# A change to a kernel

A Trainium2 kernel in raw Bass. Each change is traced through the code before it is run; then its result is given, and at the end why.

## The inputs

The reference program's inputs, by name, type and shape:

~~~text
L0_attn_hidden_states: float32 [4, 256, 512]
L0_attn_Wqkv: float32 [512, 544]
L0_attn_Wo: float32 [512, 512]
L0_ffn_qweight_gu: uint32 [64, 2752]
L0_ffn_qzeros_gu: uint32 [4, 344]
L0_ffn_scales_gu: float32 [4, 2752]
L0_ffn_g_idx_gu: int32 [512]
L0_ffn_qweight_down: uint32 [172, 512]
L0_ffn_qzeros_down: uint32 [10, 64]
L0_ffn_scales_down: float32 [10, 512]
L0_ffn_g_idx_down: int32 [1376]
~~~

## The kernel

This version passes the check below. Parts that the changes do not touch are left out, as marked.

~~~python
from contextlib import ExitStack
import numpy as np
import concourse.bass as bass
from concourse import mybir
F32 = mybir.dt.float32
F32R = mybir.dt.float32r
BF16 = mybir.dt.bfloat16
I32 = mybir.dt.int32
U32 = mybir.dt.uint32
ALU = mybir.AluOpType
ACT = mybir.ActivationFunctionType
AX_X = mybir.AxisListType.X
P = 128
EPS = 1e-5
def alibi_slopes(n):
    cp2 = 2 ** int(np.floor(np.log2(n)))
    base = 2.0 ** (-2.0 ** (-(np.log2(cp2) - 3)))
    return [float(np.float32(v)) for v in base ** np.arange(1, n + 1, dtype=np.float64)]
class Steps:
    def __init__(self, eng, sem, base=0):
        self.eng, self.sem, self.base, self.n = eng, sem, base, 0
    def did(self, ins):
        ins.then_inc(self.sem, 1)
        self.n += 1
    def wait(self):
        self.eng.wait_ge(self.sem, self.base + self.n)
def macaron_block(nc, x_in, w_qkv, w_o, qw_gu, qz_gu, sc_gu, gi_gu, qw_d, qz_d, sc_d, gi_d, out):
    B, S, D = x_in.shape
    T = B * S
    HD = (w_qkv.shape[1] - D) // 2
    NH = D // HD
    F = qw_d.shape[0] * 8
    G_GU, G_D = sc_gu.shape[0], sc_d.shape[0]
    TT = T // P
    KT = D // P
    NJ = (F + P - 1) // P
    HALF = 4 * P
    NHALF = T // HALF
    JA = 3
    FA, FB = JA * P, F - JA * P
    NG = NH // 4
    SLOPES = alibi_slopes(NH)
    RC = 2 * F + D
    KC = D + F
    EARLY = 2 * P
    assert (D, HD, S, TT % 4, NHALF) == (512, 16, 2 * P, 0, 2)
    def jw(j):
        return min(P, F - j * P)
    x_tiles = x_in.rearrange("b (t p) d -> (b t) p d", p=P)
    out_tiles = out.rearrange("b (t p) d -> (b t) p d", p=P)
    spill = nc.dram_tensor("gate_up_tail", (P, 2 * KT * 2 * FB), F32, kind="Internal").ap()
    at = [(nc.sbuf_base + 31) // 32 * 32]
    def place(name, shape, dt, size):
        t = nc.alloc_sbuf_tensor_at(name, shape, dt, offset=at[0])
        n = int(np.prod(shape[1:])) * size
        at[0] += (n + 31) // 32 * 32
        return t
# ... lines 58 to 95 left out
    wqkv = place("wqkv", [P, KT, D + 9 * HD], F32, 4)
    wo = place("wo", [P, KT, D], F32, 4)
    xa = place("xa", [P, KT, S], F32, 4)
# ... lines 99 to 101 left out
    at_t = place("at_t", [P, 2, KT, S], F32, 4)
# ... lines 103 to 111 left out
    with ctx:
        bank = [ctx.enter_context(nc.psum_tensor(f"bank{n}", [P, 512], F32)) for n in range(8)]
        acc = bank[0:4]
        gate_ps, up_ps, z_ps, s_ps = bank[4], bank[5], bank[6], bank[7]
        def sem(name):
            return ctx.enter_context(nc.semaphore(name))
# ... lines 118 to 146 left out
        xt_lo = sem("xt_lo_ready")
# ... lines 148 to 157 left out
        a_kv = sem("kv_projected")
        a_q = sem("q_projected")
        a_qhi = sem("q_hi_ready")
        a_qlo = sem("q_lo_ready")
        a_khi = sem("k_hi_padded")
        a_klo = sem("k_lo_padded")
        a_vp = sem("v_padded")
# ... lines 165 to 169 left out
        a_ptc = sem("exp_t_copied")
        a_pv = sem("pv_done")
        a_norm = sem("attn_normed")
        a_y = sem("attn_projected")
        a_x = sem("attn_x_updated")
        stored = sem("out_stored")
        block = ctx.enter_context(nc.Block())
        NC = 3 * NJ
        LAST = NG * B - 1
        early_gu = slice(0, EARLY)
        strips = vp[:, :, :, :].rearrange("p b k (h n) -> p b k h n", n=P + HD)
        def tile_no(kind, s, t):
            return {"ffn": 4 * s + t + (8 if s >= 2 else 0), "attn": 8 + 2 * s + t}[kind]
        def w_gu(part, kt, gu, j):
            if j < JA:
                return w_a[:, part, kt, gu, j * P:(j + 1) * P]
            return w_b[:, part, kt, gu, (j - JA) * P:(j - JA) * P + jw(j)]
        def dq_dst(part, c):
            j, kind = divmod(c, 3)
            if kind == 2:
                return w_d[0:jw(j), part, j, :]
            if j < JA:
                return w_a[:, part, 2 * kind:2 * kind + 2, :, j * P:(j + 1) * P]
            return w_b[:, part, 2 * kind:2 * kind + 2, :, (j - JA) * P:(j - JA) * P + jw(j)]
        def chunk_of(buf, c):
            j, kind = divmod(c, 3)
            if kind == 2:
                return buf[0:jw(j), 0:D]
            return buf[:, 0:4 * jw(j)].rearrange("p (k g n) -> p k g n", k=2, g=2)
        def gu_cols(t, cols):
            return t[:, 0:2 * F].rearrange("p (g n) -> p g n", g=2)[:, :, cols]
        @block.sync
        def _(sp):
# ... lines 203 to 217 left out
            for t in range(4):
                sp.dma_start(x[:, t, :], x_tiles[t]).then_inc(x_in_s[t], 16)
            sp.dma_start(gint[:, D:KC], bass.AP(gi_d.tensor, 0, [[0, P], [1, F]])).then_inc(gi_in, 16)
            for c in range(3):
                load_raw(c)
            for t in range(4, TT):
                sp.dma_start(x[:, t, :], x_tiles[t]).then_inc(x_in_s[4], 16)
            for c in range(3, NC):
                load_raw(c)
            sp.wait_ge(w_lo, NC)
            qkv_rows = w_qkv.rearrange("(k p) n -> p k n", p=P)
            sp.dma_start(wqkv[:, :, 0:D], qkv_rows[:, :, 0:D]).then_inc(aw_in, 16)
            sp.dma_start(wqkv[:, :, D + 8 * HD:D + 9 * HD], qkv_rows[:, :, D + HD:D + 2 * HD])\
                .then_inc(aw_in, 16)
            for k in range(KT):
                src = qkv_rows[:, k, D:D + HD].unsqueeze(1).to_broadcast([P, 8, HD])
                sp.dma_start(wqkv[:, k, D:D + 8 * HD].rearrange("p (c n) -> p c n", c=8), src)\
                    .then_inc(aw_in, 16)
            sp.dma_start(wo[:, :, :], w_o.rearrange("(k p) n -> p k n", p=P)).then_inc(aw_in, 16)
            tail = w_b[:, :, :, :, :].bitcast(F32).rearrange("p a k g n -> p (a k g n)")
            sp.dma_start(spill, tail).then_inc(spilled, 16)
            sp.wait_ge(spilled, 16)
            sp.wait_ge(a_pv, LAST + 1)
            sp.wait_ge(a_norm, 2 * (LAST + 1))
            sp.dma_start(tail, spill).then_inc(refilled, 16)
            sp.wait_ge(refilled, 16)
            for t in range(TT):
                sp.wait_ge(x_upd, TT + t + 1)
                sp.dma_start(out_tiles[t], x[:, t, :]).then_inc(stored, 16)
            sp.wait_ge(stored, 16 * TT)
        @block.gpsimd
        def _(pool):
# ... lines 250 to 269 left out
            st.wait()
            st.did(nc.gpsimd.tensor_tensor(gi, gf.bitcast(I32), gi, ALU.add))
            st.wait()
            st.did(nc.gpsimd.tensor_scalar(gf, gi, float(G_D - 1), 0.0, ALU.min, ALU.max))
# ... lines 274 to 283 left out
            for b in range(2):
                nc.gpsimd.memset(strips[:, b, :, :, 64:64 + HD], 1.0).then_inc(vp_set, 1)
        @block.scalar
        def _(act):
            act.dma_start(gint[:, 0:D], bass.AP(gi_gu.tensor, 0, [[0, P], [1, D]])).then_inc(gi_in, 16)
            act.wait_ge(zeroed, 1)
            act.dma_start(zraw[96:96 + G_GU, 0:F // 4], qz_gu).then_inc(z_in, 16)
# ... lines 291 to 304 left out
            nc.scalar.copy(table[96:128, 2 * F:RC], zint[96:128, 2 * F:RC]).then_inc(z_tab, 1)
            def xt_high(s, t):
                act.wait_ge(tr_ok, tile_no("ffn", s, t) + 1)
                src = bank[6 + t % 2][:, :].rearrange("p (k n) -> p k n", k=KT)
                nc.scalar.copy(xt[:, 0, :, t * P:(t + 1) * P], src).then_inc(xt_hi, 1)
            def dq_high(c):
                act.wait_ge(dq_mul, c + 1)
                nc.scalar.copy(dq_dst(0, c), chunk_of(wf[:, c % 2, :], c)).then_inc(w_hi, 1)
            def silu(s, j):
                n = NJ * s + j
                act.wait_ge(gate_ok, n + 1)
                if n >= 2:
                    act.wait_ge(h_ok, n - 1)
                nc.scalar.activation(sil[0:jw(j), n % 2, :], gate_ps[0:jw(j), :], ACT.Silu)\
                    .then_inc(sil_ok, 1)
            def h_high(s, j):
                n = NJ * s + j
                act.wait_ge(h_ok, n + 1)
                if n >= 2:
                    act.wait_ge(down_ok, n - 1)
                nc.scalar.copy(hs[0:jw(j), n % 2, 0, :], hf[0:jw(j), n % 2, :]).then_inc(h_hi, 1)
            def x_copy(b):
                for t in range(2):
                    act.wait_ge(tr_ok, tile_no("attn", b, t) + 1)
                    nc.scalar.copy(xa[:, :, t * P:(t + 1) * P],
                                   bank[6 + t][:, :].rearrange("p (k n) -> p k n", k=KT)).then_inc(a_xt, 1)
            def k_high(b):
                act.wait_ge(a_kv, b + 1)
                for h in range(4):
                    nc.scalar.activation(kp[:, b % 2, 0, h, :], bank[6][:, 0:S], ACT.Copy,
                                         scale=headmask[:, h:h + 1]).then_inc(a_khi, 1)
            def q_high(b, i):
                act.wait_ge(a_q, 2 * b + i + 1)
                for g in range(4 * i, 4 * i + 4):
                    src = bank[7 - i][64 * (g % 2):64 * (g % 2) + 64, (g // 2 % 2) * S:(g // 2 % 2 + 1) * S]
                    nc.scalar.activation(qp[0:64, b % 2, g, :], src, ACT.Copy, scale=HD ** -0.5)\
                        .then_inc(a_qhi, 1)
            def scale_rest(r):
                rows = 96 - 32 * r
                if r == 0:
                    act.wait_ge(sb_in, 48)
                else:
                    act.wait_ge(s_sub, r)
                nc.scalar.copy(gu_cols(table[0:rows, :], slice(EARLY, F)),
                               gu_cols(sraw[0:rows, :], slice(EARLY, F))).then_inc(s_conv, 1)
            for t in range(4):
                xt_high(0, t)
            nc.scalar.copy(gu_cols(table[96:128, :], slice(EARLY, F)),
                           gu_cols(zint[96:128, :], slice(EARLY, F))).then_inc(z_tab, 1)
# ... lines 354 to 365 left out
            for t in range(4):
                xt_high(1, t)
            for j in range(NJ):
                silu(1, j)
# ... lines 370 to 374 left out
            k_high(0)
            q_high(0, 0)
            q_high(0, 1)
            def exps(n):
                act.wait_ge(a_max, n + 1)
                heads, w = (4, P) if n % 3 == 0 else (2, S)
                for h in range(heads):
                    r = sc[:, n % 4, h * w:(h + 1) * w]
                    ins = nc.scalar.activation(r, r, ACT.Exp, bias=nmax[:, n % 4, h:h + 1])
                ins.then_inc(a_exp, 1)
            def exp_t(n):
                g, u = divmod(n, 3)
                act.wait_ge(a_pt, n + 1)
                heads = pt[:, g % 2, :].rearrange("p (h n) -> p h n", h=4)
                if u == 0:
                    dst, src = heads[:, :, 0:P], bank[2 + n % 2][:, :].rearrange("p (h n) -> p h n", h=4)
                else:
                    dst = heads[:, 2 * u - 2:2 * u, P:3 * P]
                    src = bank[2 + n % 2][:, :].rearrange("p (h n) -> p h n", h=2)
                nc.scalar.copy(dst, src).then_inc(a_ptc, 1)
            def between(m):
                b, g = divmod(m, NG)
                if b + 1 < B:
                    if g == 4:
                        x_copy(b + 1)
                    if g == 5:
                        k_high(b + 1)
                    if g in (6, 7):
                        q_high(b + 1, g - 6)
                elif g in (4, 6):
                    xt_high(2, g - 4)
                    xt_high(2, g - 3)
            for n in range(3):
                exps(n)
            for m in range(LAST + 1):
                for u in range(3):
                    if m < LAST:
                        exps(3 * m + 3 + u)
                    exp_t(3 * m + u)
                    if u == 0:
                        between(m)
            for j in range(NJ):
                silu(2, j)
                h_high(2, j)
            for t in range(4):
                xt_high(3, t)
            for j in range(NJ):
                silu(3, j)
                h_high(3, j)
        @block.vector
        def _(dve):
            st = Steps(dve, dve_step)
            def moments(tiles):
                for t in tiles:
                    st.did(nc.vector.bn_stats(stats[:, t % 4, :], x[:, t, :]))
                st.wait()
                for t in tiles:
                    st.did(nc.vector.bn_aggr(mv[:, t, :], stats[:, t % 4, :]))
            def rstds(half):
                a, u, y = nwt[:, 0, :], nwt[:, 1, :], rstd[:, 4 * half:4 * half + 4]
                st.wait()
                st.did(nc.vector.tensor_scalar(a, mv[:, 4 * half:4 * half + 4, 1], EPS, None, ALU.add))
                st.wait()
                st.did(nc.vector.tensor_scalar(u.bitcast(I32), a.bitcast(I32), 1, None,
                                               ALU.logical_shift_right))
                st.wait()
                st.did(nc.vector.tensor_scalar(y.bitcast(I32), u.bitcast(I32), -1.0, float(0x5f3759df),
                                               ALU.mult, ALU.add))
                for _ in range(3):
                    st.wait()
                    st.did(nc.vector.tensor_tensor(u, y, y, ALU.mult))
                    st.wait()
                    st.did(nc.vector.tensor_tensor(u, u, a, ALU.mult))
                    st.wait()
                    st.did(nc.vector.tensor_scalar(u, u, -0.5, 1.5, ALU.mult, ALU.add))
                    st.wait()
                    st.did(nc.vector.tensor_tensor(y, y, u, ALU.mult))
                st.wait()
            def xn_tile(n, tile):
                if n >= 2:
                    dve.wait_ge(tr_ok, n - 1)
                nc.vector.tensor_scalar(xn[:, n % 2, :], x[:, tile, :], mv[:, tile, 0:1],
                                        rstd[:, tile:tile + 1], ALU.subtract, ALU.mult).then_inc(xn_ok, 1)
            def xt_low(s, t):
                dve.wait_ge(xt_hi, 4 * s + t + 1)
                src = bank[6 + t % 2][:, :].rearrange("p (k n) -> p k n", k=KT)
                nc.vector.tensor_tensor(xt[:, 1, :, t * P:(t + 1) * P], src,
                                        xt[:, 0, :, t * P:(t + 1) * P].bitcast(F32), ALU.subtract)\
                    .then_inc(xt_lo, 1)
            def ffn_xn(s, t):
                xn_tile(tile_no("ffn", s, t), 4 * (s % 2) + t)
            def dequant(c):
                kind = c % 3
                dve.wait_ge(raw_in[c % 4], sum(16 if k % 3 == 2 else 64 for k in range(c % 4, c + 1, 4)))
                rows = jw(c // 3) if kind == 2 else P
                flat = raw[0:rows, c % 4, 0:(D if kind == 2 else 4 * jw(c // 3))]
                st.did(nc.vector.tensor_scalar(flat, flat, shifts[0:rows, :], 15,
                                               ALU.logical_shift_right, ALU.bitwise_and))
# ... lines 473 to 482 left out
            def h_mul(s, j):
                n = NJ * s + j
                dve.wait_ge(up_ok, n + 1)
                dve.wait_ge(sil_ok, n + 1)
                if n >= 2:
                    dve.wait_ge(h_hi, n - 1)
                nc.vector.tensor_tensor(hf[0:jw(j), n % 2, :], sil[0:jw(j), n % 2, :],
                                        up_ps[0:jw(j), :], ALU.mult).then_inc(h_ok, 1)
            def h_low(s, j):
                n = NJ * s + j
                dve.wait_ge(h_hi, n + 1)
                nc.vector.tensor_tensor(hs[0:jw(j), n % 2, 1, :], hf[0:jw(j), n % 2, :],
                                        hs[0:jw(j), n % 2, 0, :].bitcast(F32), ALU.subtract)\
                    .then_inc(h_lo, 1)
            def ffn_out(s):
                dve.wait_ge(down_ok, NJ * (s + 1))
                for t in range(4):
                    r = x[:, 4 * (s % 2) + t, :]
                    nc.vector.scalar_tensor_tensor(out=r, in0=acc[t][:, :], scalar=0.5, in1=r,
                                                   op0=ALU.mult, op1=ALU.add).then_inc(x_upd, 1)
            nc.vector.memset(gu_cols(sraw[0:96, :], early_gu), 0.0).then_inc(zeroed_a, 1)
            nc.vector.memset(sraw[0:96, 2 * F:RC], 0.0).then_inc(zeroed_a, 1)
# ... lines 505 to 523 left out
            for rows in (96, 64, 32):
                for cols in (lambda t: gu_cols(t, early_gu), lambda t: t[:, 2 * F:RC]):
                    ins = nc.vector.tensor_copy(cols(table[0:rows, :]), cols(sraw[0:rows, :]))
                    if rows == 32:
                        ins.then_inc(s_early, 1)
                    else:
                        st.did(ins)
                if rows > 32:
                    st.wait()
# ... lines 533 to 540 left out
            st.wait()
            st.did(nc.vector.tensor_tensor(gf, gf, gi, ALU.add))
            st.wait()
            st.did(nc.vector.tensor_scalar(gf, gf, float(G_GU - 1), 0.0, ALU.min, ALU.max))
# ... lines 545 to 549 left out
            rstds(0)
            ffn_xn(0, 0)
            ffn_xn(0, 1)
            for t in range(4):
                xt_low(0, t)
                if t < 2:
                    ffn_xn(0, t + 2)
            dequant(0)
            for r in range(2):
# ... lines 559 to 566 left out
            for j in range(NJ):
# ... lines 568 to 576 left out
                if j == NJ - 2:
                    moments(range(6, 8))
                    rstds(1)
                    ffn_xn(1, 0)
                    ffn_xn(1, 1)
            for t in range(4):
                xt_low(1, t)
                if t < 2:
                    ffn_xn(1, t + 2)
            ffn_out(0)
            for j in range(NJ):
# ... lines 588 to 592 left out
                if j == 3:
                    rstds(0)
                    for t in range(2):
                        xn_tile(tile_no("attn", 0, t), t)
            def k_low(b):
                if b == 0:
                    dve.wait_ge(vp_set, 2)
                dve.wait_ge(a_khi, 4 * b + 4)
                for kt in range(2):
                    v4 = bank[6][:, S + kt * HD * 4:S + (kt + 1) * HD * 4].rearrange("p (h n) -> p h n", h=4)
                    nc.vector.tensor_copy(strips[:, b % 2, kt, :, 0:HD], v4).then_inc(a_vp, 1)
                for h in range(4):
                    nc.vector.scalar_tensor_tensor(out=kp[:, b % 2, 1, h, :], in0=bank[6][:, 0:S],
                                                   scalar=headmask[:, h:h + 1],
                                                   in1=kp[:, b % 2, 0, h, :].bitcast(F32),
                                                   op0=ALU.mult, op1=ALU.subtract).then_inc(a_klo, 1)
            def q_low(b, i):
                dve.wait_ge(a_qhi, NG * b + 4 * i + 4)
                for g in range(4 * i, 4 * i + 4):
                    src = bank[7 - i][64 * (g % 2):64 * (g % 2) + 64, (g // 2 % 2) * S:(g // 2 % 2 + 1) * S]
                    nc.vector.scalar_tensor_tensor(out=qp[64:128, b % 2, g, :], in0=src, scalar=HD ** -0.5,
                                                   in1=qp[0:64, b % 2, g, :].bitcast(F32),
                                                   op0=ALU.mult, op1=ALU.subtract).then_inc(a_qlo, 1)
            def attn_out(b, t):
                dve.wait_ge(a_y, 2 * b + t + 1)
                r = x[:, 2 * b + t, :]
                nc.vector.tensor_tensor(r, bank[6 + t][:, :], r, ALU.add).then_inc(a_x, 1)
            k_low(0)
            q_low(0, 0)
            q_low(0, 1)
            ffn_out(1)
            def masked(n):
                g, u = divmod(n, 3)
                dve.wait_ge(a_s, n + 1)
                if n >= 4:
                    dve.wait_ge(a_pt, n - 3)
                heads, w = (4, P) if u == 0 else (2, S)
                d = dist[:, 0, :] if u == 0 else dist[:, 1:3, :].rearrange("p a b -> p (a b)")
                for h in range(heads):
                    slope = SLOPES[4 * (g % NG) + (h if u == 0 else 2 * u - 2 + h)]
                    ins = nc.vector.scalar_tensor_tensor(
                        out=sc[:, n % 4, h * w:(h + 1) * w], in0=d, scalar=slope,
                        in1=bank[n % 2][:, h * w:(h + 1) * w], op0=ALU.mult, op1=ALU.add)
                ins.then_inc(a_sb, 1)
                dve.wait_ge(a_sb, n + 1)
                nc.vector.tensor_reduce(nmax[:, n % 4, 0:heads],
                                        sc[:, n % 4, :].rearrange("p (h n) -> p h n", h=heads),
                                        AX_X, ALU.max, negate=True).then_inc(a_max, 1)
            def normalise(g):
                o, b = bank[4 + g % 2], g // NG
                dve.wait_ge(a_pv, g + 1)
                if g >= 1:
                    dve.wait_ge(a_norm, 2 * g)
                nc.vector.reciprocal(rden[0:64, :], o[64:128, 0:S]).then_inc(a_norm, 1)
                dve.wait_ge(a_norm, 2 * g + 1)
                r = 64 * (g % 2)
                nc.vector.tensor_tensor(at_t[r:r + 64, b % 2, g % NG // 2, :], o[0:64, 0:S], rden[0:64, :],
                                        ALU.mult).then_inc(a_norm, 1)
            def between(m):
                b, g = divmod(m, NG)
                if b >= 1 and g in (2, 3):
                    attn_out(b - 1, g - 2)
                if b + 1 < B:
                    if g == 5:
                        k_low(b + 1)
                    if g in (6, 7):
                        q_low(b + 1, g - 6)
                    if g == 2:
                        for t in range(2):
                            xn_tile(tile_no("attn", b + 1, t), 2 * b + 2 + t)
                else:
                    if g == 2:
                        ffn_xn(2, 0)
                        ffn_xn(2, 1)
                    if g in (4, 6):
                        xt_low(2, g - 4)
                        xt_low(2, g - 3)
                    if g == 4:
                        ffn_xn(2, 2)
                        ffn_xn(2, 3)
                if b == 0 and g in (1, 4):
                    if g == 1:
                        dve.wait_ge(x_upd, 8)
                    moments(range(4, 6) if g == 1 else range(6, 8))
                if (b, g) == (1, 0):
                    rstds(1)
                if (b, g) == (2, 4):
                    dve.wait_ge(a_x, 4)
                    moments(range(0, 2))
                if (b, g) == (3, 0):
                    moments(range(2, 4))
                if (b, g) == (3, 1):
                    rstds(0)
            for n in range(3):
                masked(n)
            for m in range(LAST + 1):
                for u in range(3):
                    if m < LAST:
                        masked(3 * m + 3 + u)
                    if u == 0:
                        if m >= 2:
                            normalise(m - 2)
                        between(m)
            normalise(LAST - 1)
            normalise(LAST)
            attn_out(B - 1, 0)
            attn_out(B - 1, 1)
            for j in range(NJ):
                h_mul(2, j)
                h_low(2, j)
                if j == NJ - 4:
                    dve.wait_ge(a_x, TT)
                    moments(range(4, 8))
                if j == NJ - 3:
                    rstds(1)
                    ffn_xn(3, 0)
                    ffn_xn(3, 1)
            for t in range(4):
                xt_low(3, t)
                if t < 2:
                    ffn_xn(3, t + 2)
            ffn_out(2)
            for j in range(NJ):
                h_mul(3, j)
                h_low(3, j)
            ffn_out(3)
        @block.tensor
        def _(pe):
            def transposes(n, ps):
                pe.wait_ge(xn_ok, n + 1)
                for k in range(KT):
                    ins = nc.tensor.transpose(ps[:, k * P:(k + 1) * P], xn[:, n % 2, k * P:(k + 1) * P],
                                              ident[:, :])
                ins.then_inc(tr_ok, 1)
            def ffn_transposes(s, t):
                if t >= 2:
                    pe.wait_ge(xt_lo, 4 * s + t - 1)
                transposes(tile_no("ffn", s, t), bank[6 + t % 2])
            def broadcasts(c):
                j, kind = divmod(c, 3)
                if c == 2:
                    pe.wait_ge(oh_d, 1)
# ... lines 735 to 739 left out
                for ps, lo, hi in ((z_ps, 96, 128), (s_ps, 0, 96)):
                    if kind == 2:
                        ins = nc.tensor.matmul(ps[0:jw(j), :], onehot[lo:hi, D + j * P:D + j * P + jw(j)],
                                               table[lo:hi, 2 * F:RC], start=True, stop=True)
                    else:
                        for k in range(2):
                            kt = 2 * kind + k
                            ins = nc.tensor.matmul(
                                ps[:, 2 * k * jw(j):2 * (k + 1) * jw(j)].rearrange("p (g n) -> p g n", g=2),
                                onehot[lo:hi, kt * P:(kt + 1) * P],
                                gu_cols(table[lo:hi, :], slice(j * P, j * P + jw(j))), start=True, stop=True)
                ins.then_inc(dq_bc, 1)
            PARTS = ((0, 0), (1, 0), (0, 1))
            def gate_up(s, j, gu):
                n = NJ * s + j
                if j == 0 and gu == 0:
                    pe.wait_ge(xt_hi, 4 * (s + 1))
                    pe.wait_ge(xt_lo, 4 * (s + 1))
                if s == 0 and gu == 0:
                    pe.wait_ge(w_hi, 3 * j + 2)
                    pe.wait_ge(w_lo, 3 * j + 2)
                if s == 2 and j == JA and gu == 0:
                    pe.wait_ge(refilled, 16)
                if s == 2 and j == 0:
                    pe.wait_ge(a_norm, 2 * (LAST + gu))
                if n >= 1:
                    pe.wait_ge(*((sil_ok, n) if gu == 0 else (h_ok, n)))
                ps = (gate_ps, up_ps)[gu]
                for k in range(KT):
                    for q, (a, b) in enumerate(PARTS):
                        ins = nc.tensor.matmul(ps[0:jw(j), :], w_gu(a, k, gu, j), xt[:, b, k, :],
                                               start=(k == 0 and q == 0), stop=(k == KT - 1 and q == 2))
                ins.then_inc((gate_ok, up_ok)[gu], 1)
            def down(s, j):
                n = NJ * s + j
                pe.wait_ge(h_hi, n + 1)
                pe.wait_ge(h_lo, n + 1)
                if s == 0:
                    pe.wait_ge(w_hi, 3 * j + 3)
                    pe.wait_ge(w_lo, 3 * j + 3)
                if s in (1, 3) and j == 0:
                    pe.wait_ge(x_upd, 4 * s)
                for t in range(4):
                    for q, (a, b) in enumerate(PARTS):
                        ins = nc.tensor.matmul(acc[t][:, :], hs[0:jw(j), n % 2, a, t * P:(t + 1) * P],
                                               w_d[0:jw(j), b, j, :],
                                               start=(j == 0 and q == 0), stop=(j == NJ - 1 and q == 2))
                ins.then_inc(down_ok, 1)
            def project_kv(b):
                pe.wait_ge(a_xt, 2 * b + 2)
                if b == 0:
                    pe.wait_ge(aw_in, 16 * (KT + 3))
                for k in range(KT):
                    nc.tensor.matmul(bank[6][:, 0:S], wqkv[:, k, D:D + 8 * HD], xa[:, k, :], start=(k == 0),
                                     stop=(k == KT - 1))
                for kt in range(2):
                    for k in range(KT):
                        v_cols = wqkv[:, k, D + 8 * HD:D + 9 * HD].unsqueeze(1).to_broadcast([P, 4, HD])
                        o = bank[6][:, S + kt * 4 * HD:S + (kt + 1) * 4 * HD].rearrange(
                            "p (h n) -> p h n", h=4)
                        ins = nc.tensor.matmul(o, xa[:, k, kt * P:(kt + 1) * P], v_cols,
                                               start=(k == 0), stop=(k == KT - 1))
                ins.then_inc(a_kv, 1)
            def project_q(b, i):
                if i == 1:
                    pe.wait_ge(a_klo, 4 * b + 4)
                    pe.wait_ge(a_vp, 2 * b + 2)
                for m in (2 * i, 2 * i + 1):
                    for k in range(KT):
                        ins = nc.tensor.matmul(bank[7 - i][:, (m % 2) * S:(m % 2 + 1) * S],
                                               wqkv[:, k, m * P:(m + 1) * P], xa[:, k, :],
                                               start=(k == 0), stop=(k == KT - 1))
                ins.then_inc(a_q, 1)
            def scores(n):
                g, u = divmod(n, 3)
                b = g // NG
                if n < 2:
                    pe.wait_ge(x_upd, 4 + n + 1)
                else:
                    pe.wait_ge(a_sb, n - 1)
                if u == 0:
                    pe.wait_ge(a_qlo, g + 1)
                    if g % NG == 0:
                        pe.wait_ge(a_klo, 4 * b + 4)
                for part in range(2):
                    if u == 0:
                        q, k = qp[:, b % 2, g % NG, 0:P], kp[:, b % 2, part, :, 0:P]
                    else:
                        q, k = qp[:, b % 2, g % NG, P:S], kp[:, b % 2, part, 2 * u - 2:2 * u, :]
                    ins = nc.tensor.matmul(bank[n % 2][:, :].rearrange("p (h n) -> p h n", h=k.shape[1]),
                                           q, k, start=(part == 0), stop=(part == 1))
                ins.then_inc(a_s, 1)
            def exp_transposes(n):
                pe.wait_ge(a_exp, n + 1)
                if n >= 2:
                    pe.wait_ge(a_ptc, n - 1)
                for i in range(4):
                    ins = nc.tensor.transpose(bank[2 + n % 2][:, i * P:(i + 1) * P],
                                              sc[:, n % 4, i * P:(i + 1) * P], ident[:, :])
                ins.then_inc(a_pt, 1)
            def weighted_values(g):
                pe.wait_ge(a_ptc, 3 * g + 3)
                b = g // NG
                if g % NG == 0:
                    pe.wait_ge(a_vp, 2 * b + 2)
                if g >= 2:
                    pe.wait_ge(a_norm, 2 * (g - 1))
                o = bank[4 + g % 2]
                for h in range(4):
                    e = 3 * P * h
                    nc.tensor.matmul(o[:, 0:S], vp[:, b % 2, 0, h * P:(h + 1) * P], pt[:, g % 2, e:e + S],
                                     start=(h == 0), stop=False, skip_group_check=True)
                    ins = nc.tensor.matmul(o[:, P:S], vp[:, b % 2, 1, h * P:(h + 1) * P],
                                           pt[:, g % 2, e + S:e + S + P], start=False, stop=(h == 3),
                                           skip_group_check=True)
                ins.then_inc(a_pv, 1)
            def project_out(b, t):
                pe.wait_ge(a_norm, 2 * NG * (b + 1))
                for k in range(KT):
                    ins = nc.tensor.matmul(bank[6 + t][:, :], at_t[:, b % 2, k, t * P:(t + 1) * P],
                                           wo[:, k, :], start=(k == 0), stop=(k == KT - 1))
                ins.then_inc(a_y, 1)
            def extra(m):
                b, g = divmod(m, NG)
                if b >= 1 and g in (1, 2):
                    project_out(b - 1, g - 1)
                if b + 1 < B:
                    if g == 3:
                        for t in range(2):
                            if b >= 1:
                                pe.wait_ge(a_x, 2 * b)
                            transposes(tile_no("attn", b + 1, t), bank[6 + t])
                    if g == 4:
                        project_kv(b + 1)
                    if g in (5, 6):
                        project_q(b + 1, g - 5)
                elif g in (3, 5):
                    if g == 3:
                        pe.wait_ge(a_x, 2 * b)
                    ffn_transposes(2, g - 3)
                    ffn_transposes(2, g - 2)
            pe.wait_ge(consts, 1)
            for t in range(2):
                ffn_transposes(0, t)
            pe.wait_ge(s_early, 2)
            pe.wait_ge(z_tab, 2)
            pe.wait_ge(oh_gu, 1)
            for t in range(2, 4):
                ffn_transposes(0, t)
            pe.wait_ge(xt_lo, 4)
            for c in range(3):
                broadcasts(c)
            for j in range(NJ):
                if j + 1 < NJ:
                    broadcasts(3 * j + 3)
                gate_up(0, j, 0)
                if j + 1 < NJ:
                    broadcasts(3 * j + 4)
                gate_up(0, j, 1)
                if j + 1 < NJ:
                    broadcasts(3 * j + 5)
                else:
                    ffn_transposes(1, 0)
                    ffn_transposes(1, 1)
                if j >= 1:
                    down(0, j - 1)
            ffn_transposes(1, 2)
            ffn_transposes(1, 3)
            down(0, NJ - 1)
            for j in range(NJ):
                gate_up(1, j, 0)
                if j == 5:
                    for t in range(2):
                        transposes(tile_no("attn", 0, t), bank[6 + t])
                gate_up(1, j, 1)
                if j == NJ - 1:
                    project_kv(0)
                    project_q(0, 0)
                if j >= 1:
                    down(1, j - 1)
            project_q(0, 1)
            down(1, NJ - 1)
            pe.wait_ge(consts, 3)
            for n in range(3):
                scores(n)
            for m in range(LAST + 1):
                for u in range(3):
                    if m < LAST:
                        scores(3 * m + 3 + u)
                    exp_transposes(3 * m + u)
                if m >= 1:
                    weighted_values(m - 1)
                extra(m)
            weighted_values(LAST)
            gate_up(2, 0, 0)
            project_out(B - 1, 0)
            project_out(B - 1, 1)
            gate_up(2, 0, 1)
            for j in range(1, NJ):
                gate_up(2, j, 0)
                gate_up(2, j, 1)
                if j == NJ - 1:
                    pe.wait_ge(a_x, TT)
                    ffn_transposes(3, 0)
                    ffn_transposes(3, 1)
                down(2, j - 1)
            ffn_transposes(3, 2)
            ffn_transposes(3, 3)
            down(2, NJ - 1)
            for j in range(NJ):
                gate_up(3, j, 0)
                gate_up(3, j, 1)
                if j >= 1:
                    down(3, j - 1)
            down(3, NJ - 1)
_INS = ["L0_attn_hidden_states", "L0_attn_Wqkv", "L0_attn_Wo", "L0_ffn_qweight_gu", "L0_ffn_qzeros_gu",
        "L0_ffn_scales_gu", "L0_ffn_g_idx_gu", "L0_ffn_qweight_down", "L0_ffn_qzeros_down",
        "L0_ffn_scales_down", "L0_ffn_g_idx_down"]
def kernel(**inputs):
# ... lines 959 to 962 left out
    for name in _INS:
# ... lines 964 to 967 left out
        args.append(nc.dram_tensor(f"in_{name}", a.shape, mybir.dt.from_np(a.dtype), kind="ExternalInput").ap())
    shape = inputs["L0_attn_hidden_states"].shape
    out = nc.dram_tensor("out", shape, F32, kind="ExternalOutput").ap()
# ... lines 971 to 974 left out
~~~

## The check

Each version is built for the chip and then run in the instruction-level simulator with its race detector on. The run must end, and the outputs must be finite and agree with the reference within bounds. A version can fail by a data race, a semaphore race, a deadlock, NaN or inf, wrong values, a read of memory that it has not written, or a refusal by the build. The simulator fills memory that was never written with NaN and refuses most reads of bytes that still belong to an earlier tile.

## Change 1, to the kernel above

~~~diff
--- before.py
+++ after.py
@@ -395,15 +395,15 @@
             def between(m):
                 b, g = divmod(m, NG)
                 if b + 1 < B:
-                    if g == 4:
+                    if g == 2:
                         x_copy(b + 1)
-                    if g == 5:
+                    if g == 3:
                         k_high(b + 1)
-                    if g in (6, 7):
-                        q_high(b + 1, g - 6)
-                elif g in (4, 6):
-                    xt_high(2, g - 4)
+                    if g in (4, 5):
+                        q_high(b + 1, g - 4)
+                elif g in (3, 5):
                     xt_high(2, g - 3)
+                    xt_high(2, g - 2)
             for n in range(3):
                 exps(n)
             for m in range(LAST + 1):
@@ -616,7 +616,7 @@
             def attn_out(b, t):
                 dve.wait_ge(a_y, 2 * b + t + 1)
                 r = x[:, 2 * b + t, :]
-                nc.vector.tensor_tensor(r, bank[6 + t][:, :], r, ALU.add).then_inc(a_x, 1)
+                nc.vector.tensor_tensor(r, bank[7 - t][:, :], r, ALU.add).then_inc(a_x, 1)
             k_low(0)
             q_low(0, 0)
             q_low(0, 1)
@@ -650,26 +650,6 @@
                                         ALU.mult).then_inc(a_norm, 1)
             def between(m):
                 b, g = divmod(m, NG)
-                if b >= 1 and g in (2, 3):
-                    attn_out(b - 1, g - 2)
-                if b + 1 < B:
-                    if g == 5:
-                        k_low(b + 1)
-                    if g in (6, 7):
-                        q_low(b + 1, g - 6)
-                    if g == 2:
-                        for t in range(2):
-                            xn_tile(tile_no("attn", b + 1, t), 2 * b + 2 + t)
-                else:
-                    if g == 2:
-                        ffn_xn(2, 0)
-                        ffn_xn(2, 1)
-                    if g in (4, 6):
-                        xt_low(2, g - 4)
-                        xt_low(2, g - 3)
-                    if g == 4:
-                        ffn_xn(2, 2)
-                        ffn_xn(2, 3)
                 if b == 0 and g in (1, 4):
                     if g == 1:
                         dve.wait_ge(x_upd, 8)
@@ -677,21 +657,39 @@
                 if (b, g) == (1, 0):
                     rstds(1)
                 if (b, g) == (2, 4):
-                    dve.wait_ge(a_x, 4)
+                    dve.wait_ge(a_x, 2)
                     moments(range(0, 2))
                 if (b, g) == (3, 0):
+                    dve.wait_ge(a_x, 4)
                     moments(range(2, 4))
                 if (b, g) == (3, 1):
                     rstds(0)
+                if b + 1 < B:
+                    if g == 0:
+                        for t in range(2):
+                            xn_tile(tile_no("attn", b + 1, t), 2 * b + 2 + t)
+                    if g == 3:
+                        k_low(b + 1)
+                    if g in (4, 5):
+                        q_low(b + 1, g - 4)
+                else:
+                    if g in (3, 5):
+                        xt_low(2, g - 3)
+                        xt_low(2, g - 2)
+                    if g in (1, 3):
+                        ffn_xn(2, g - 1)
+                        ffn_xn(2, g)
+                if b >= 1 and g in (6, 7):
+                    attn_out(b - 1, g - 6)
             for n in range(3):
                 masked(n)
             for m in range(LAST + 1):
                 for u in range(3):
                     if m < LAST:
                         masked(3 * m + 3 + u)
-                    if u == 0:
-                        if m >= 2:
-                            normalise(m - 2)
+                    if u == 0 and m >= 2:
+                        normalise(m - 2)
+                    if u == 1:
                         between(m)
             normalise(LAST - 1)
             normalise(LAST)
@@ -785,31 +783,32 @@
                                                w_d[0:jw(j), b, j, :],
                                                start=(j == 0 and q == 0), stop=(j == NJ - 1 and q == 2))
                 ins.then_inc(down_ok, 1)
-            def project_kv(b):
+            def project_k(b):
                 pe.wait_ge(a_xt, 2 * b + 2)
                 if b == 0:
                     pe.wait_ge(aw_in, 16 * (KT + 3))
                 for k in range(KT):
                     nc.tensor.matmul(bank[6][:, 0:S], wqkv[:, k, D:D + 8 * HD], xa[:, k, :], start=(k == 0),
                                      stop=(k == KT - 1))
-                for kt in range(2):
-                    for k in range(KT):
-                        v_cols = wqkv[:, k, D + 8 * HD:D + 9 * HD].unsqueeze(1).to_broadcast([P, 4, HD])
-                        o = bank[6][:, S + kt * 4 * HD:S + (kt + 1) * 4 * HD].rearrange(
-                            "p (h n) -> p h n", h=4)
-                        ins = nc.tensor.matmul(o, xa[:, k, kt * P:(kt + 1) * P], v_cols,
-                                               start=(k == 0), stop=(k == KT - 1))
-                ins.then_inc(a_kv, 1)
-            def project_q(b, i):
-                if i == 1:
+            def project_v(kt):
+                for k in range(KT):
+                    v_cols = wqkv[:, k, D + 8 * HD:D + 9 * HD].unsqueeze(1).to_broadcast([P, 4, HD])
+                    o = bank[6][:, S + kt * 4 * HD:S + (kt + 1) * 4 * HD].rearrange("p (h n) -> p h n", h=4)
+                    ins = nc.tensor.matmul(o, xa[:, k, kt * P:(kt + 1) * P], v_cols,
+                                           start=(k == 0), stop=(k == KT - 1))
+                if kt == 1:
+                    ins.then_inc(a_kv, 1)
+            def project_q(b, i, steps):
+                if i == 1 and steps[0] == 0:
                     pe.wait_ge(a_klo, 4 * b + 4)
                     pe.wait_ge(a_vp, 2 * b + 2)
-                for m in (2 * i, 2 * i + 1):
-                    for k in range(KT):
-                        ins = nc.tensor.matmul(bank[7 - i][:, (m % 2) * S:(m % 2 + 1) * S],
-                                               wqkv[:, k, m * P:(m + 1) * P], xa[:, k, :],
-                                               start=(k == 0), stop=(k == KT - 1))
-                ins.then_inc(a_q, 1)
+                for n in steps:
+                    m, k = divmod(n, KT)
+                    ins = nc.tensor.matmul(bank[7 - i][:, m * S:(m + 1) * S],
+                                           wqkv[:, k, (2 * i + m) * P:(2 * i + m + 1) * P], xa[:, k, :],
+                                           start=(k == 0), stop=(k == KT - 1))
+                if steps[-1] == 2 * KT - 1:
+                    ins.then_inc(a_q, 1)
             def scores(n):
                 g, u = divmod(n, 3)
                 b = g // NG
@@ -837,47 +836,57 @@
                     ins = nc.tensor.transpose(bank[2 + n % 2][:, i * P:(i + 1) * P],
                                               sc[:, n % 4, i * P:(i + 1) * P], ident[:, :])
                 ins.then_inc(a_pt, 1)
-            def weighted_values(g):
-                pe.wait_ge(a_ptc, 3 * g + 3)
+            def weighted_values(g, heads):
                 b = g // NG
-                if g % NG == 0:
-                    pe.wait_ge(a_vp, 2 * b + 2)
-                if g >= 2:
-                    pe.wait_ge(a_norm, 2 * (g - 1))
+                if heads[0] == 0:
+                    if g % NG == 0:
+                        pe.wait_ge(a_vp, 2 * b + 2)
+                    if g >= 2:
+                        pe.wait_ge(a_norm, 2 * (g - 1))
+                pe.wait_ge(a_ptc, 3 * g + (3 if heads[-1] >= 2 else 2))
                 o = bank[4 + g % 2]
-                for h in range(4):
+                for h in heads:
                     e = 3 * P * h
                     nc.tensor.matmul(o[:, 0:S], vp[:, b % 2, 0, h * P:(h + 1) * P], pt[:, g % 2, e:e + S],
                                      start=(h == 0), stop=False, skip_group_check=True)
                     ins = nc.tensor.matmul(o[:, P:S], vp[:, b % 2, 1, h * P:(h + 1) * P],
                                            pt[:, g % 2, e + S:e + S + P], start=False, stop=(h == 3),
                                            skip_group_check=True)
-                ins.then_inc(a_pv, 1)
-            def project_out(b, t):
+                if heads[-1] == 3:
+                    ins.then_inc(a_pv, 1)
+            def project_out(b, t, steps):
                 pe.wait_ge(a_norm, 2 * NG * (b + 1))
-                for k in range(KT):
-                    ins = nc.tensor.matmul(bank[6 + t][:, :], at_t[:, b % 2, k, t * P:(t + 1) * P],
+                for k in steps:
+                    ins = nc.tensor.matmul(bank[7 - t][:, :], at_t[:, b % 2, k, t * P:(t + 1) * P],
                                            wo[:, k, :], start=(k == 0), stop=(k == KT - 1))
-                ins.then_inc(a_y, 1)
-            def extra(m):
+                if steps[-1] == KT - 1:
+                    ins.then_inc(a_y, 1)
+            def extra(m, u):
                 b, g = divmod(m, NG)
-                if b >= 1 and g in (1, 2):
-                    project_out(b - 1, g - 1)
                 if b + 1 < B:
-                    if g == 3:
-                        for t in range(2):
-                            if b >= 1:
-                                pe.wait_ge(a_x, 2 * b)
-                            transposes(tile_no("attn", b + 1, t), bank[6 + t])
-                    if g == 4:
-                        project_kv(b + 1)
-                    if g in (5, 6):
-                        project_q(b + 1, g - 5)
-                elif g in (3, 5):
-                    if g == 3:
-                        pe.wait_ge(a_x, 2 * b)
-                    ffn_transposes(2, g - 3)
-                    ffn_transposes(2, g - 2)
+                    if g == 1 and u >= 1:
+                        if u == 1:
+                            pe.wait_ge(a_qlo, NG * (b + 1))
+                            if b >= 2:
+                                pe.wait_ge(a_x, 2 * (b - 1))
+                        transposes(tile_no("attn", b + 1, u - 1), bank[5 + u])
+                    if g == 2 and u == 0:
+                        project_k(b + 1)
+                    if g == 2 and u >= 1:
+                        project_v(u - 1)
+                    if g in (3, 4):
+                        project_q(b + 1, g - 3, (range(0, 2), range(2, 5), range(5, 8))[u])
+                elif g in (2, 4) and u >= 1:
+                    if g == 2:
+                        pe.wait_ge(a_x, 2 * (b - 1))
+                    ffn_transposes(2, g - 2 + u - 1)
+                if b >= 1 and g in (5, 6):
+                    if u == 0:
+                        if b + 1 < B:
+                            pe.wait_ge(a_qlo, NG * (b + 1) + 4 * (g - 4))
+                        else:
+                            pe.wait_ge(xt_lo, 12)
+                    project_out(b - 1, g - 5, (range(0, 1), range(1, 2), range(2, 4))[u])
             pe.wait_ge(consts, 1)
             for t in range(2):
                 ffn_transposes(0, t)
@@ -913,11 +922,13 @@
                         transposes(tile_no("attn", 0, t), bank[6 + t])
                 gate_up(1, j, 1)
                 if j == NJ - 1:
-                    project_kv(0)
-                    project_q(0, 0)
+                    project_k(0)
+                    project_v(0)
+                    project_v(1)
+                    project_q(0, 0, range(2 * KT))
                 if j >= 1:
                     down(1, j - 1)
-            project_q(0, 1)
+            project_q(0, 1, range(2 * KT))
             down(1, NJ - 1)
             pe.wait_ge(consts, 3)
             for n in range(3):
@@ -927,13 +938,15 @@
                     if m < LAST:
                         scores(3 * m + 3 + u)
                     exp_transposes(3 * m + u)
-                if m >= 1:
-                    weighted_values(m - 1)
-                extra(m)
-            weighted_values(LAST)
+                    if m >= 1:
+                        weighted_values(m - 1, (range(0, 2), range(2, 3), range(3, 4))[u])
+                    extra(m, u)
+            weighted_values(LAST, range(4))
             gate_up(2, 0, 0)
-            project_out(B - 1, 0)
-            project_out(B - 1, 1)
+            pe.wait_ge(a_x, TT - 2)
+            project_out(B - 1, 0, range(KT))
+            project_out(B - 1, 1, range(KT))
+            gate_up(2, 0, 1)
             gate_up(2, 0, 1)
             for j in range(1, NJ):
                 gate_up(2, j, 0)
~~~

### Trace

1. Hunks in order.
- ACT `between`: `x_copy` to g=2, `k_high` to g=3, `q_high` to g=4,5, `xt_high(2,·)` to g=3,5; banks 6, 7.
- `attn_out` reads `bank[7 - t]`.
- DVE `between` reordered: attention `xn_tile` at g=0, `k_low` g=3, `q_low` g=4,5, `ffn_xn(2,·)` g=1,3, `xt_low` g=3,5, `attn_out` g=6,7; new `a_x` waits; the call moves to u=1.
- `project_kv` split into `project_k`, `project_v`; `project_q` takes steps; `a_kv`, `a_q`.
- `weighted_values`, `project_out` take subranges; `project_out` writes `bank[7 - t]`; `extra(m, u)` has new waits on `a_qlo`, `a_x`, `xt_lo`.
- Prologue calls renamed.
- Main PE loop interleaved per u; new `pe.wait_ge(a_x, TT - 2)`; `gate_up(2, 0, 1)` stands twice.

2. Sizes. D=512, HD=16 give NH=32, NG=8, KT=4. NHALF=2 gives T=1024, TT=8, B=4, LAST=31. F=172·8=1376 gives NJ=11; for s=2, j=0, n=2·NJ.

3. Prologue, b=0. Same instructions, increments and waits as before. Nothing moves.

4. `weighted_values(m-1, heads)`. Heads 0,1 wait `a_ptc >= 3g+2`: `exp_t(3g)` wrote columns 0:P of all heads and `exp_t(3g+1)` columns P:3P of heads 0,1. Heads 2 and 3 wait 3g+3. The accumulation group stays in `bank[4 + g % 2]`; the interleaved matmuls target banks 0–3, 6, 7. The Trainium skill, "PSUM — Partial Sum Buffer", says a first matmul clears written-bits only in its own bank, so the open group survives. Is `pt` slot g%2 rewritten early? `exp_t(3(g+2))` waits `a_pt`, raised by a transpose issued at m=g+2, after all of `weighted_values(g)` at m=g+1. The Trainium skill, "TensorE: Matmul & The Clock Gate", states matmuls finish in program order. Closed.

5. Cycle check, b=0. PE m=1,u=1 waits `a_qlo >= 8` (met by the DVE prologue) and `xn_ok` for tile 10, issued by DVE at m=0,u=1, which waits `tr_ok >= 9`, already met. PE m=2,u=0: `project_k(1)` waits `a_xt >= 4`; ACT runs `x_copy(1)` at m=2,u=0 after `exps(9)` and `exp_t(6)`. These need `scores(9)` and `exp_transposes(6)`, both issued before `extra(2,0)`. PE m=4,u=0 waits `a_klo >= 8`; `k_low(1)` is at DVE m=3,u=1, behind `masked(13)`, whose `scores(13)` is PE m=3,u=1. `q_low(1,0)` at DVE m=4 needs `q_high(1,0)` at ACT m=4,u=0, which needs `a_q >= 3` from PE m=3,u=2. All point backwards; no cycle.

6. Banks 6/7 for b=1,2. `project_k` writes bank 6 after `a_xt` covers both copies. `project_q(·,0)` writes bank 7 later on PE, after the same wait. `project_out(0,0)` writes bank 7 at m=13 after `a_qlo >= 16+4 = 20`, which is `q_low(2,0)`, the last reader of bank 7. `project_out(0,1)` writes bank 6 after 24, `q_low(2,1)`. At b=2, g=1 the transposes wait `a_x >= 2`, the reads of `attn_out(0,·)` at m=14,15. Each overwrite has its wait.

7. `at_t` slot reuse. `project_out(0,1)` ends at m=14; `normalise(16)` rewrites slot 0 after `a_pv >= 17`, raised at PE m=17. Ordered through PE completion order.

8. Statistics. `rstds(1)` at (1,0) now precedes `xn_tile` of tiles 4,5 in the same `between`, ending in `st.wait()`. `moments(0,2)` at (2,4) waits `a_x >= 2` (tiles 0,1, m=14,15); `moments(2,4)` at (3,0) waits 4 (m=22,23). `rstds(0)` at (3,1) precedes `ffn_xn(2,0)`. The values are right.

9. b=3. PE m=26 transposes tiles 16,17 after `a_x >= 4`. `ffn_transposes(2,2)` waits `xt_lo >= 9`, `(2,3)` waits 10; DVE issues those at m=27. `ffn_xn(2,2)` waits `tr_ok >= 17`, met at m=26. `project_out(2,·)` waits `xt_lo >= 12`; `xt_low(2,2)`, `(2,3)` come at DVE m=29,u=1, behind `masked(91)`, which needs `scores(91)`, issued at PE m=29,u=1. But `extra(29,0)` with `pe.wait_ge(xt_lo, 12)` stands at PE m=29,u=0, before `scores(91)`.

10. Following that. g=5, b=3, u=0: the `elif g in (2, 4)` branch is skipped, `b >= 1 and g in (5, 6)` holds, `b + 1 < B` is false, so PE executes `pe.wait_ge(xt_lo, 12)`. Counts: s=0 and s=1 give 8, `xt_low(2,0)`, `(2,1)` at m=27 give 10; 11 and 12 come only from `between(29)`. DVE order in m=29: u=0 `masked(90)`, `normalise(27)`; u=1 `masked(3*29+3+1 = 91)`, then `between(29)`. `masked(91)` opens with `dve.wait_ge(a_s, 92)`. PE order in m=29: u=0 `scores(90)`, bringing `a_s` to 91, `exp_transposes(87)`, `weighted_values(28, 0..1)`, `extra(29,0)`; `scores(91)` follows. PE stalls at `xt_lo = 10`, DVE at `a_s = 91`. Each waits on the other.

11. Does the same shape occur earlier, correcting step 6, which checked only bank coverage? At b=1, g=6 (m=14), u=0, PE waits `a_qlo >= 24`: `q_low(2,1)` is at DVE m=13,u=1, earlier. It needs `q_high(2,1)` at ACT m=13,u=0, needing `a_q` from PE m=12,u=2. At g=5 the wait for 20 is DVE m=12,u=1. `scores(3m+3)` waits `a_qlo >= m+2`, at m=7 value 9, from m=4. The `a_x` waits at m=17 and m=26 are met at DVE m=15 and m=23; `attn_out(0,1)` at m=15,u=1 needs `a_y >= 2` from PE m=14,u=2. No earlier cycle; m=29 is the first.

12. Is a race met before m=29? `qp` slot (b+1)%2 written at ACT m=8b+4: last read by scores of batch b−1, long ordered through `a_q`. `kp`, `strips` written at g=3: `weighted_values(8b-1)` ends at PE m=8b, before `a_kv`. `xa` rewritten at g=2 after `tr_ok`, later on PE than the previous `project_q`. `xt` at m=27 was last read by `gate_up(1,·)`, ordered through `tr_ok`. `x_copy` t=0 reads bank 6 after its `tr_ok` wait, and PE next writes bank 6 in `project_k`, after `a_xt` covers both copies. At b=3 the transposes into banks 6/7 follow `q_low(3,·)`: PE waited `a_qlo >= 32` only partly, 32 at m=22 in the `project_out` guard (24+8), which covers both. At b=0, g=1 the `a_qlo >= 8` wait covers it. None found.

13. The doubled `gate_up(2, 0, 1)`. The second call rewrites `up_ps` (bank 5) with only `h_ok >= 2·NJ` met, while `h_mul(2,0)` may read it, and shifts `up_ok` by one. It stands after the main loop, past the stall of step 10, and is never reached.

14. Weighing. Operands and engines are unchanged in kind, and no space is added. The cycle at m=29 between `pe.wait_ge(xt_lo, 12)` and `dve.wait_ge(a_s, 92)` holds on every schedule and precedes the bank-5 race of step 13. The run is expected to stop in a deadlock during the last batch.

Verdict before the run: it deadlocks (chance of passing: 2 in 100).

### Result

The version deadlocked.

~~~text
DeadlockException: Deadlock detected!
simulate(): machine quiescent with 17 timeline(s) still parked — deadlock:
  core 0 I-1194: parked on SemWait { wait: SyncWait { sync_type: semaphore, id: 156, ant_name: Some("max_ready"), wait_mode: sem_ge_imm, wait_value: Some(92), wait_reg: None }, receive_overhead_ns: 8 }
  core 0 I-240: parked on SemWait { wait: SyncWait { sync_type: semaphore, id: 160, ant_name: Some("pv_done"), wait_mode: sem_ge_imm, wait_value: Some(32), wait_reg: None }, receive_overhead_ns: 0 }
  core 0 I-2915: parked on SemWait { wait: SyncWait { sync_type: semaphore, id: 154, ant_name: Some("scores_done"), wait_mode: sem_ge_imm, wait_value: Some(92), wait_reg: None }, receive_overhead_ns: 11 }
[cut]
~~~

## Trying a fix

Steps 9 and 10: `scores_done` at 92 is DVE's `masked(91)`, `max_ready` at 92 likely ACT's `exps(91)`, `pv_done` at 32 SP's refill. The `xt_lo` wait must follow `scores(91)`, so it moves to u=1. Step 13's doubled call goes too.

~~~diff
--- before.py
+++ after.py
@@ -881,11 +881,11 @@
                         pe.wait_ge(a_x, 2 * (b - 1))
                     ffn_transposes(2, g - 2 + u - 1)
-                if b >= 1 and g in (5, 6):
-                    if u == 0:
+                if b >= 1 and g in (5, 6) and u >= 1:
+                    if u == 1:
                         if b + 1 < B:
                             pe.wait_ge(a_qlo, NG * (b + 1) + 4 * (g - 4))
                         else:
                             pe.wait_ge(xt_lo, 12)
-                    project_out(b - 1, g - 5, (range(0, 1), range(1, 2), range(2, 4))[u])
+                    project_out(b - 1, g - 5, range(2 * u - 2, 2 * u))
             pe.wait_ge(consts, 1)
             for t in range(2):
@@ -948,5 +948,4 @@
             project_out(B - 1, 1, range(KT))
             gate_up(2, 0, 1)
-            gate_up(2, 0, 1)
             for j in range(1, NJ):
                 gate_up(2, j, 0)
~~~

At m=29, u=1, `scores(91)` precedes the wait, so DVE can finish `masked(91)` and both `xt_low` calls. `project_out` still covers k=0..3 and raises `a_y` at u=2, before `attn_out` needs it one group later. Removing the duplicate restores the `up_ok` count and closes the bank 5 race. The remaining risk is an overlay or an earlier `x_upd` wait in left-out lines, which the earlier `xn_tile` calls may rely on; it looks small. Chance of passing: 88 in 100.

The patched version passed the check.

The run confirms that the patched version ends without deadlock or race; it was not run on a chip. The patch cures the fault. It gives up the three-part split of `project_out` and its u=0 share in all batches, not just the last. "must follow `scores(91)`" is too strong: `xt_low(2, 2)` and `xt_low(2, 3)` placed before `masked(91)` at VectorE's u=0 would also do. Dropping the doubled call was not tested alone.

## Why change 1 failed

The deciding rule comes from the code: an engine runs its stream in order, so a wait never clears when the increment it needs depends on an instruction that stands behind the wait. Before the change, `project_out(2, ·)` ran at g=1, 2, ahead of the last batch's transposes at g=3, whose `a_x` wait protected banks 6 and 7; `project_out` itself needed no wait on `xt_lo`. A chip would hang too (not run); the Trainium skill, "Debugging Trainium Hangs", names unsatisfiable semaphore waits as a cause.

The trace in hindsight. Step 10 decided it, by placing the guard and `scores(91)` in TensorE's order. The printed part of the message does not show the wait on `xt_lo`; it shows the other side of the cycle, the wait for `scores_done` at 92. Change 1's own run, which came as far as the wait for `scores_done` at 92 with no race reported, bears out, for the simulator, the conclusions of steps 5, 11 and 12: no earlier cycle and no race. Step 5's "already met" for the prologue waits rested partly on left-out lines. The second fault of step 13, the doubled `gate_up(2, 0, 1)`, was never reached, so its race is not run; the patched version does not have the second call.

To carry over. When side work is moved between slots of a loop unrolled on several engines, place each new wait and the increment that meets it by (m, u), and check that no wait ahead of that increment needs an instruction issued after the new wait. Do this separately for the last batch, which takes another branch.
